# A change to a kernel

A Trainium2 kernel in Tile for eight cores. Each change is traced through the code before it is run; then its result is given, and at the end why.

## The inputs

From the reference program:

~~~python
kernel_name = 'mk_sandwich_d1_jaxref_r4_da72ca'
_drawn_inputs = setup_float32
def setup_float32(seed: int=0):
    np.random.seed(seed)
    _w = jnp.asarray
    def _L0_attn_setup():
        import jax, jax.numpy as jnp
        import numpy as np
        DIM = 256
        DIM_HEAD = 64
        HEADS = DIM // DIM_HEAD
        B, N = (2, 512)
        LN_EPS = 1e-05
        RMS_EPS = 1e-08
        def _rmsnorm(x, gamma):
            d = x.shape[-1]
            norm = jnp.linalg.norm(x, axis=-1, keepdims=True) * d ** (-0.5)
            return x / jnp.maximum(norm, RMS_EPS) * gamma
        def _layernorm(x, gamma, beta):
            mu = jnp.mean(x, axis=-1, keepdims=True)
            var = jnp.var(x, axis=-1, keepdims=True)
            return (x - mu) * jax.lax.rsqrt(var + LN_EPS) * gamma + beta
        key = jax.random.key(0)
        ks = jax.random.split(key, 8)
        s = DIM ** (-0.5)
        return {'x': jax.random.normal(ks[0], (B, N, DIM), dtype=jnp.float32), 'ln_gamma': jnp.ones((DIM,), jnp.float32), 'ln_beta': jnp.zeros((DIM,), jnp.float32), 'q_gamma': jnp.ones((DIM_HEAD,), jnp.float32), 'k_gamma': jnp.ones((DIM_HEAD,), jnp.float32), 'w_q': jax.random.normal(ks[1], (DIM, DIM), jnp.float32) * s, 'w_k': jax.random.normal(ks[2], (DIM, DIM), jnp.float32) * s, 'w_v': jax.random.normal(ks[3], (DIM, DIM), jnp.float32) * s, 'w_o': jax.random.normal(ks[4], (DIM, DIM), jnp.float32) * s, 'b_o': jnp.zeros((DIM,), jnp.float32)}
    _L0_attn_in = _L0_attn_setup()
    def _L0_ffn_setup():
        import jax, jax.numpy as jnp
        import numpy as np
        B, S, H, E = (2, 2048, 256, 8)
        SCALE = 0.5
        key = jax.random.key(0)
        k1, k2 = jax.random.split(key)
        x = jax.random.normal(k1, (B, S, H), dtype=jnp.float32)
        gate_w = jax.random.normal(k2, (E, H), dtype=jnp.float32) * 0.02
        coeff = SCALE * (1.0 + 0.05 * jnp.arange(E, dtype=jnp.float32))
        expert_w = coeff[:, None, None] * jnp.eye(H, dtype=jnp.float32)
        return {'x': x, 'gate_w': gate_w, 'expert_w': expert_w}
    _L0_ffn_in = _L0_ffn_setup()
    _d = {'L0_attn_x': _L0_attn_in['x'], 'L0_attn_ln_gamma': _L0_attn_in['ln_gamma'], 'L0_attn_ln_beta': _L0_attn_in['ln_beta'], 'L0_attn_q_gamma': _L0_attn_in['q_gamma'], 'L0_attn_k_gamma': _L0_attn_in['k_gamma'], 'L0_attn_w_q': _L0_attn_in['w_q'], 'L0_attn_w_k': _L0_attn_in['w_k'], 'L0_attn_w_v': _L0_attn_in['w_v'], 'L0_attn_w_o': _L0_attn_in['w_o'], 'L0_attn_b_o': _L0_attn_in['b_o'], 'L0_ffn_gate_w': _L0_ffn_in['gate_w'], 'L0_ffn_expert_w': _L0_ffn_in['expert_w']}
    _x0 = _d['L0_attn_x']
    _d['L0_attn_x'] = jax.random.normal(jax.random.fold_in(jax.random.key(0), 1), (2, 2048, 256), dtype=_x0.dtype)
    del _x0
    return _d
def setup_float32(seed=0):
    import zlib
    import numpy as np
    out = dict(_drawn_inputs(seed))
    spreads = {'L0_attn_ln_gamma': (1.0, 0.2),
     'L0_attn_ln_beta': (0.0, 0.1),
     'L0_attn_q_gamma': (1.0, 0.2),
     'L0_attn_k_gamma': (1.0, 0.2),
     'L0_attn_b_o': (0.0, 0.1)}
    factors = {}
    for name, (base, spread) in spreads.items():
        noise = np.random.default_rng([zlib.crc32(name.encode()), seed]).standard_normal(out[name].shape)
        drawn = base * np.exp(spread * noise) if base else spread * noise
        out[name] = jnp.asarray(drawn.astype(out[name].dtype))
    for name, factor in factors.items():
        out[name] = (out[name] * factor).astype(out[name].dtype)
    return out
def setup_inputs():
    return {k: jnp.asarray(v).astype(jnp.bfloat16) for k, v in setup_float32(0).items()}
~~~

## The kernel

This version passes the check below. Parts that the changes do not touch are left out, as marked.

~~~python
import numpy as np
from concourse import mybir
import concourse.bass as bass
from concourse.libnrt import (
    PhysicalAddress,
    get_dma_mask_from_physical,
    logical_to_physical_core_id,
)
F32 = mybir.dt.float32
BF = mybir.dt.bfloat16
U32 = mybir.dt.uint32
AF = mybir.ActivationFunctionType
ALU = mybir.AluOpType
POOL = mybir.EngineType.Pool
SP = mybir.EngineType.SP
P = 128
EPS = 1e-5
NT = 4
NH = 4
DH = 64
VW = NH * (DH + 1)
NE = 8
TAIL = ((3, "P1"), (1, "E0"), (2, "8o"), (3, "P2"), (2, "8a"), (1, "E5"), (0, "F1"), (2, "P7"), (3, "P3"), (2, "8b"),
        (3, "P4"), (0, "F2"), (1, "E7"), (3, "P5"), (0, "F3"), (2, "E1"), (3, "P6"), (1, "F1"), (2, "E7"), (3, "8o"), (1, "F2"),
        (3, "8a"), (1, "F3"), (2, "F1"), (3, "P7"), (2, "F2"), (3, "8b"), (2, "F3"), (3, "E7"), (3, "F1"), (3, "F2"), (3, "F3"))
SMAX = 60.0
def input_shard_spec():
    return {"L0_attn_x": ("core_a", ("core_b", "hbm"), None)}
def _engines(ps, pd, taken, want):
    free = get_dma_mask_from_physical(ps, pd) & ~taken
    mine = [e for e in range(16) if free >> e & 1][:want]
    assert len(mine) == want
    return sum(1 << e for e in mine)
def _constants():
    import ml_dtypes
    gsel = np.zeros((8, 4, P))
    for j in range(4):
        for hh in range(2):
            gsel[2 * j + hh, j, hh * 64:(hh + 1) * 64] = 1.0
    b = ml_dtypes.bfloat16
    return np.eye(P).astype(b), gsel.reshape(8, -1).astype(b)
def kernel(tc, ins, outs):
    nc = tc.nc
# ... lines 44 to 46 left out
    with ExitStack() as es:
        sb = es.enter_context(tc.tile_pool(name="sb", bufs=1))
        wk = es.enter_context(tc.tile_pool(name="wk", bufs=2))
        ps = es.enter_context(tc.tile_pool(name="ps", bufs=1, space=bass.MemoryType.PSUM))
        KW = 2 * 256
        VC = 2 * VW
        def kvtile(name):
            return sb.tile([P, KW + VC], BF, name=name)
        def kview(t):
            return t[:, 0:KW].rearrange("p (m k) -> p m k", m=2)
        def vview(t):
            return t[:, KW:KW + VC].rearrange("p (t h d) -> p t h d", t=2, h=NH)
        own = [kvtile(f"own{c}") for c in range(2)]
        remote = [[kvtile(f"rem{c}{i}") for i in range(3)] for c in range(2)]
        G = [sb.tile([P, 8, 256], BF, name=f"G{i}") for i in range(NT)]
        G2 = sb.tile([P, 8, NT, 256], BF, name="Gx")
        x_sb = sb.tile([P, NT, 256], BF, name="x_sb")
        wqkv = sb.tile([P, 3, 2, 256], BF, name="wqkv")
        ident_t = sb.tile([P, P], BF, name="ident")
        ident = ident_t[:]
        gsel = sb.tile([P, 4, P], BF, name="gsel")
        sel = sb.tile([P, 4, P], BF, name="sel")
        e0_t = sb.tile([P, P], BF, name="e0")
        e0 = e0_t[:]
        iota = sb.tile([P, NE, P], BF, name="iota")
        gb = sb.tile([4, P], BF, name="gb")
        gbf = sb.tile([P, 4], F32, name="gbf")
        qkg = sb.tile([8, 2, DH], BF, name="qkg")
        wo = sb.tile([P, 2, 256], BF, name="wo")
        gw = sb.tile([P, 256], BF, name="gw")
        bo = sb.tile([P, 256], BF, name="bo")
        ew = sb.tile([P, NE, 2, 256], BF, name="ew")
        eps2 = sb.tile([P, 1], F32, name="eps2")
        eps1 = sb.tile([P, 1], F32, name="eps1")
        rn = sb.tile([P, 512], BF, name="rn")
        mhalf = sb.tile([P, 4], F32, name="mhalf")
        cen = sb.tile([P, 2, 256], BF, name="cen")
        xc = sb.tile([P, NT, 256], F32, name="xc")
# ... lines 85 to 88 left out
        def wview(n):
            return ins[n].rearrange("(o p) i -> p o i", p=P)
# ... lines 91 to 134 left out
        wu = ps.tile([P, 512], F32, name="wu", tag="m", bufs=3)
        def warm(n, tag):
            w_ = ps.tile([P, 512], F32, name="wu", tag=tag, bufs=3 if tag == "m" else 1)
            for _ in range(n):
                nc.tensor.matmul(w_[:], lhsT=ident, rhs=sel[:].rearrange("p j c -> p (j c)"), start=True, stop=True)
        for _ in range(9):
            nc.tensor.matmul(wu[:], lhsT=rn[:, 0:128], rhs=rn[:], start=True, stop=True)
        def mtile(dt=F32):
            n = 512 if dt == F32 else 1024
            return ps.tile([P, n], dt, name="m", tag="m", bufs=3)
        z = sb.tile([P, NT, 256], BF, name="z")
        xnT = sb.tile([P, 2, 512], BF, name="xnT")
        qT = sb.tile([P, 2, 512], BF, name="qT")
        wqkT = sb.tile([P, 2, 512], BF, name="wqkT")
        wvT = sb.tile([P, 2, 256], BF, name="wvT")
        mv = sb.tile([P, NT, 2], F32, name="mv")
        lv = sb.tile([P, NT], F32, name="lv")
        rs = sb.tile([P, NT], F32, name="rs")
        nc.vector.memset(cen[:], -1.0 / 256)
        def stats01(c):
            for t in (2 * c, 2 * c + 1):
                st = wk.tile([P, 6], F32, name="st")
                nc.vector.bn_stats(st[:], x_sb[:, t, :])
                nc.vector.bn_aggr(mv[:, t, :], st[:])
        def rstd0(c):
            s = slice(2 * c, 2 * c + 2)
            nc.scalar.activation(lv[:, s], mv[:, s, 1], AF.Ln, scale=1.0 + EPS, bias=eps2[:])
            nc.scalar.activation(rs[:, s], lv[:, s], AF.Exp, scale=-0.5)
        def zmul(c):
            for t in (2 * c, 2 * c + 1):
                nc.vector.tensor_scalar(z[:, t, :], x_sb[:, t, :], mv[:, t, 0:1], rs[:, t:t + 1],
                                        op0=ALU.subtract, op1=ALU.mult)
        def ztrans(c):
            tp = [mtile(BF) for _ in range(2)]
            for i in range(2):
                for d in range(2):
                    nc.tensor.transpose(tp[i][:, d * 128:(d + 1) * 128],
                                        z[:, 2 * c + d, i * 128:(i + 1) * 128], ident)
            return tp
        def chunk(c):
            return slice(c * 256, (c + 1) * 256)
        def proj1(c, w):
            o = ps.tile([P, 2, 256], F32, name="proj", tag="m" if w else "O", bufs=3 if w else 1)
            for j in range(2):
                for i in range(2):
                    nc.tensor.matmul(o[:, j, :], lhsT=wqkT[:, i, (2 * w + j) * 128:(2 * w + j + 1) * 128],
                                     rhs=xnT[:, i, chunk(c)], start=(i == 0), stop=(i == 1))
            return o
        def vproj(c):
            vv = mtile()
            for d in range(2):
                for i in range(2):
                    nc.tensor.matmul(vv[:, d * 256:(d + 1) * 256],
                                     lhsT=xnT[:, i, (2 * c + d) * 128:(2 * c + d + 1) * 128], rhs=wvT[:, i, :],
                                     start=(i == 0), stop=(i == 1))
            return vv
        def vevac(c, vv, eng):
            o = vview(own[c])[:, :, :, 0:DH]
            i_ = vv[:].rearrange("p (t h d) -> p t h d", t=2, h=NH)
            if eng == "act":
                nc.scalar.copy(o, i_)
            else:
                nc.vector.tensor_copy(o, i_)
        def selmm(sq):
            ss = mtile()
            for n, j in enumerate((2, 3, 0, 1)):
                nc.tensor.matmul(ss[:, 0:256], lhsT=sel[:, j, :], rhs=sq[:, j, :], start=(n == 0), stop=(n == 3))
            return ss
        def clamp(ss):
            sc = wk.tile([8, 256], F32, name="sc")
            nc.vector.tensor_scalar(sc[:], ss[0:8, 0:256], 64.0 * 1e-16, None, op0=ALU.max)
            return sc
        def rnorm(c, sc):
            ls = wk.tile([8, 256], F32, name="ls")
            nc.scalar.activation(ls[:], sc[:], AF.Ln)
            nc.scalar.activation(rn[0:8, chunk(c)], ls[:], AF.Exp, scale=-0.5)
        def gselmm(c):
            rep = ps.tile([P, 4, 256], F32, name="rep", tag="S", bufs=2)
            for j in (2, 3, 0, 1):
                nc.tensor.matmul(rep[:, j, :], lhsT=gsel[:, j, :], rhs=rn[:, chunk(c)], start=True, stop=True)
            return rep
        sqs, qks = {}, {}
        for c_ in range(2):
            sqs[c_] = wk.tile([P, 4, 256], BF, name="sq")
            qks[c_] = wk.tile([P, 4, 256], BF, name="qks")
        def square(c, w, o):
            nc.scalar.activation(sqs[c][:, 2 * w:2 * w + 2, :], o[:], AF.Square)
        def evac(c, w, o):
            nc.vector.tensor_copy(qks[c][:, 2 * w:2 * w + 2, :], o[:])
        def mults(c, qk, rep):
            nc.vector.tensor_tensor(kview(own[c]), qk[:, 2:4, :], rep[:, 2:4, :], op=ALU.mult)
            nc.vector.tensor_tensor(qT[:, :, chunk(c)], qk[:, 0:2, :], rep[:, 0:2, :], op=ALU.mult)
        def xnevac(c, tp):
            nc.scalar.activation(xnT[:, 0, chunk(c)], tp[0][:, 0:256], AF.Identity, scale=gbf[:, 0:1], bias=gbf[:, 2:3])
            nc.vector.tensor_scalar(xnT[:, 1, chunk(c)], tp[1][:, 0:256], gbf[:, 1:2], gbf[:, 3:4],
                                    op0=ALU.mult, op1=ALU.add)
        def wtrans(ws):
            pt = ps.tile([P, 2, 2, 128], BF, name="pt", tag="S" if ws < 2 else "O", bufs=2 if ws < 2 else 1)
            for i in range(2):
                for o in range(2):
                    nc.tensor.transpose(pt[:, i, o, :], wqkv[:, ws, o, i * 128:(i + 1) * 128], ident)
            return pt
        wT4 = wqkT[:].rearrange("p i (w c) -> p i w c", w=2)
        def fold(pt):
            return pt[:].rearrange("p i o k -> p i (o k)")
# ... lines 240 to 261 left out
        gq8 = sb.tile([8, DH], F32, name="gq8")
# ... lines 263 to 286 left out
        def exchange(c):
            src, dst = own[c], remote[c]
            for arm in tc.SwitchCoreId([POOL], n=256):
                lg = arm.logical
                base4 = lg - lg % 4
                me = lg % 4
                ps_ = int(arm) % 128
                def transfer(d, taken, want, sem):
                    pd = logical_to_physical_core_id(base4 + (me ^ d), arm.node_id_4, trn_type="TRN2")
                    pa = PhysicalAddress.from_phys(pd)
                    return bass.RemoteDMATransfer(
                        dma_engine_mask=_engines(ps_, pd, taken, want), srcs=[src[:]],
                        dsts=[bass.Dst(dst[d - 1][:], rid=pa.rid, pnc=pa.pnc, write_sem=sem.sem)])
                cc.remote_dma_fused([transfer(1, 0, 16, sem_kv[c][0])], local_sem=sem_kvs[c][0])
                cc.remote_dma_fused([transfer(2, 0xff00, 8, sem_kv[c][1]), transfer(3, 0x00ff, 8, sem_kv[c][1])],
                                    local_sem=sem_kvs[c][1])
            cc.wait_inc(sem_kv[c][0], 16, acquire=[dst[0][:]])
            cc.wait_inc(sem_kv[c][1], 16, acquire=[d[:] for d in dst[1:]])
# ... lines 305 to 311 left out
        for t, chunks in runs:
            left = sum(len(c) for u, c in runs if u == t) - seen.get(t, 0) - len(chunks)
            for n, kv in enumerate(chunks):
                end = None
                if n == len(chunks) - 1:
                    end = "final" if left == 0 else "add" if t in seen else "park"
                steps.append((t, kv, n == 0, end, t in seen))
            seen[t] = seen.get(t, 0) + len(chunks)
        oloc = [sb.tile([P, NH, DH + 1], F32, name=f"oloc{t}") for t in range(NT)]
        NS = len(steps)
        Sb, PPb, Ob = {}, {}, [None]
        def qk_mm(n):
            t, pair = steps[n][0:2]
            S = ps.tile([P, 2, 2, 2, 128], F32, name="S", tag="S", bufs=2)
            kt = kview(pair)
            for j in range(2):
                for m in range(2):
                    for r in range(2):
                        rows = slice(r * 64, (r + 1) * 64)
                        nc.tensor.matmul(S[:, r, j, m, :], lhsT=kt[rows, m, j * 128:(j + 1) * 128],
                                         rhs=qT[rows, m, t * 128:(t + 1) * 128], start=True, stop=True)
            Sb[n] = S
        def expo(n):
            pp = wk.tile([P, 2, 2, 2, 128], BF, name="pp", bufs=4)
            nc.scalar.activation(pp[:], Sb.pop(n)[:], AF.Exp)
            PPb[n] = pp
        def pv_mm(n):
            t, pair, first, end, parked = steps[n]
            pp = PPb.pop(n)
            if first:
                Ob[0] = ps.tile([P, 512], F32, name="O", tag="O")
            O = Ob[0]
            vt = vview(pair)
            for j in range(2):
                for h in range(NH):
                    nc.tensor.matmul(O[:, h * 65:(h + 1) * 65], lhsT=pp[:, h % 2, j, h // 2, :],
                                     rhs=vt[:, j, h, :], start=(first and j == 0 and h == 0),
                                     stop=(end is not None and j == 1 and h == 3), skip_group_check=True)
            Ov = O[:, 0:VW].rearrange("p (h d) -> p h d", h=NH)
            if end == "park":
                nc.vector.tensor_copy(oloc[t][:], Ov)
            elif end == "add":
                nc.vector.tensor_tensor(oloc[t][:], oloc[t][:], Ov, op=ALU.add)
            elif end == "final":
                g = ffn(t, O, oloc[t] if parked else None)
                bg.append([next(g) + 1, g, t])
        woT = sb.tile([P, 2, 256], BF, name="woT")
        ewT = sb.tile([P, NE, 2, 256], BF, name="ewT")
        gwT = sb.tile([P, 2, 8], BF, name="gwT")
        def prep():
            st = wk.tile([1, 6], F32, name="bst")
            nc.vector.bn_stats(st[:], bo[0:1, :])
            bmv = wk.tile([1, 2], F32, name="bmv")
            nc.vector.bn_aggr(bmv[:], st[:])
            nc.vector.tensor_scalar(bo[0:1, :], bo[0:1, :], bmv[:, 0:1], None, op0=ALU.subtract)
            tp = mtile(BF)
            for i in range(2):
                nc.tensor.transpose(tp[:, i * 128:(i + 1) * 128], gw[:, i * 128:(i + 1) * 128], ident)
            bound()
            nc.vector.tensor_copy(gwT[:], tp[:, 0:256].rearrange("p (i k) -> p i k", i=2)[:, :, 0:8])
            yield 1
            for i in range(2):
                tp = mtile()
                for o in range(2):
                    nc.tensor.matmul(tp[:, 0:256], lhsT=wo[:, o, i * 128:(i + 1) * 128], rhs=cen[:, o, :],
                                     start=(o == 0), stop=(o == 1))
                nc.vector.tensor_copy(woT[:, i, :], tp[:, 0:256])
                yield 1
            for e in range(NE):
                tp = mtile(BF)
                for i in range(2):
                    for o in range(2):
                        c = (i * 2 + o) * 128
                        nc.tensor.transpose(tp[:, c:c + 128], ew[:, e, o, i * 128:(i + 1) * 128], ident)
                nc.vector.tensor_copy(ewT[:, e], tp[:, 0:512].rearrange("p (i k) -> p i k", i=2))
                yield 1
        g2_ = sb.tile([8, DH], F32, name="gg2")
        gm8 = sb.tile([8, 8], F32, name="gm8")
        safe_t = sb.tile([8, 1], mybir.dt.int32, name="safe")
        def bound():
            nc.vector.tensor_tensor(g2_[:], gq8[:], gq8[:], op=ALU.mult)
            nc.vector.max(gm8[:], g2_[:])
            nc.vector.tensor_scalar(safe_t[:], gm8[:, 0:1], SMAX * SMAX, None, op0=ALU.is_le)
        done = [False]
        names = ["P0", "P1", "P2", "P3", "P4", "P5", "P6", "P7", "8o", "8a", "8b"] + [f"E{e}" for e in range(NE)] + ["F1", "F2", "F3"]
        gaps = [[1, 1, 1, 2, 1, 0, 1, 1, 1, 1, 1] + [1, 1, 2, 1, 1, 1, 1] + [99] * 4,
                [2, 1, 1, 2, 1, 1, 0, 1, 1, 1, 99] + [99] * 11,
                [1, 1, 1, 2, 1, 1, 99] + [99] * 15,
                [99] * 22]
        def ffn(t, oa, ol, dst=None):
            dst = G[t][:, 0, :] if dst is None else dst
            gap = iter(gaps[t])
            def cp(o, i):
                if done[0]:
                    nc.scalar.copy(o, i)
                else:
                    nc.vector.tensor_copy(o, i)
            def rstd(src, eps, name):
                r = wk.tile([P, 1], F32, name=name + "r")
                if done[0]:
                    junk = wk.tile([P, 256], BF, name="junk")
                    ss_ = wk.tile([P, 1], F32, name=name + "q")
                    nc.scalar.activation(junk[:], src, AF.Square, accum_out=ss_[:])
                    l = wk.tile([P, 1], F32, name=name + "l")
                    nc.scalar.activation(l[:], ss_[:], AF.Ln, scale=1.0 / 256, bias=eps1[:] if eps is None else eps)
                    nc.scalar.activation(r[:], l[:], AF.Exp, scale=-0.5)
                    return r
                st = wk.tile([P, 6], F32, name=name + "s")
                nc.vector.bn_stats(st[:], src)
                mv_ = wk.tile([P, 2], F32, name=name + "m")
                nc.vector.bn_aggr(mv_[:], st[:])
                v = wk.tile([P, 1], F32, name=name + "v")
                nc.vector.tensor_scalar(v[:], mv_[:, 1:2], EPS if eps is None else eps, None, op0=ALU.add)
                nc.gpsimd.tensor_tensor(r[:], v[:], mhalf[:, 0:1], op=ALU.pow)
                return r
            t2 = oa[:, 0:VW].rearrange("p (h d) -> p h d", h=NH)
            if ol is not None:
                oav, t2 = t2, wk.tile([P, NH, DH + 1], F32, name="t2")
                nc.vector.tensor_tensor(t2[:], oav, ol[:], op=ALU.add)
            rec = wk.tile([P, NH, 1], F32, name="rec")
            nc.vector.reciprocal(rec[:], t2[:, :, DH:DH + 1])
            on = wk.tile([P, NH, DH], BF, name="on")
            nc.vector.tensor_tensor(on[:], t2[:, :, 0:DH], rec[:].to_broadcast([P, NH, DH]), op=ALU.mult)
            yield next(gap)
            def bias():
                y_ = mtile()
                nc.tensor.matmul(y_[:, 0:256], lhsT=e0, rhs=bo[:], start=True, stop=False)
                return y_
            y = bias() if done[0] else None
            tp = mtile(BF)
            onf = on[:].rearrange("p h d -> p (h d)")
            for i in range(2):
                nc.tensor.transpose(tp[:, i * 128:(i + 1) * 128], onf[:, i * 128:(i + 1) * 128], ident)
            oT = wk.tile([P, 2, 128], BF, name="oT")
            cp(oT[:], tp[:, 0:256].rearrange("p (i k) -> p i k", i=2))
            yield next(gap)
            y = y or bias()
            for i in range(2):
                nc.tensor.matmul(y[:, 0:256], lhsT=oT[:, i, :], rhs=woT[:, i, :], start=False, stop=(i == 1))
            r1 = rstd(y[:, 0:256], None, "ya")
            yield next(gap)
            x2 = wk.tile([P, 256], BF, name="x2", bufs=4)
            nc.vector.scalar_tensor_tensor(x2[:], y[:, 0:256], r1[:], xc[:, t, :], op0=ALU.mult, op1=ALU.add)
            yield next(gap)
            tp = mtile(BF)
            for i in range(2):
                nc.tensor.transpose(tp[:, i * 128:(i + 1) * 128], x2[:, i * 128:(i + 1) * 128], ident)
            x2T = wk.tile([P, 2, 128], BF, name="x2T", bufs=3)
            cp(x2T[:], tp[:, 0:256].rearrange("p (i k) -> p i k", i=2))
            yield next(gap)
            sc = mtile()
            for i in range(2):
                nc.tensor.matmul(sc[:, 0:8], lhsT=x2T[:, i, :], rhs=gwT[:, i, :], start=(i == 0), stop=(i == 1))
            m8 = wk.tile([P, 8], F32, name="m8")
            nc.vector.max(m8[:], sc[:, 0:8])
            i8 = wk.tile([P, 8], U32, name="i8")
            nc.vector.max_index(i8[:], m8[:], sc[:, 0:8])
            ix = wk.tile([P, 1], BF, name="ix")
            nc.vector.tensor_copy(ix[:], i8[:, 0:1])
            yield next(gap)
            we = wk.tile([P, 1], F32, name="we", bufs=4)
            ir = wk.tile([P, 1, 128], BF, name="ir")
            def row_scale():
                if done[0]:
                    junk = wk.tile([P, 256], BF, name="junk")
                    ss_ = wk.tile([P, 1], F32, name="zq")
                    nc.scalar.activation(junk[:], x2[:], AF.Square, accum_out=ss_[:])
                    nc.gpsimd.tensor_scalar(we[:], ss_[:], EPS / 256, EPS * EPS, op0=ALU.mult, op1=ALU.add)
                    return
                st = wk.tile([P, 6], F32, name="zs")
                nc.vector.bn_stats(st[:], x2[:])
                mv2 = wk.tile([P, 2], F32, name="zm")
                nc.vector.bn_aggr(mv2[:], st[:])
                nc.vector.tensor_scalar(we[:], mv2[:, 1:2], EPS, EPS, op0=ALU.add, op1=ALU.mult)
            def spread():
                rp = mtile()
                nc.tensor.matmul(rp[:, 0:128], lhsT=ix[:].to_broadcast([P, P]), rhs=ident, start=True, stop=True)
                cp(ir[:, 0, :], rp[:, 0:128])
            a = wk.tile([P, 256], F32, name="a", bufs=4)
            nc.gpsimd.tensor_scalar(a[:], x2[:], mv[:, t, 0:1], None, op0=ALU.add)
            for piece in (spread, row_scale) if done[0] or t == 2 else (row_scale, spread):
                piece()
                yield next(gap)
            oh = wk.tile([P, NE, 1, 128], BF, name="oh", bufs=3)
            mx = wk.tile([P, 2, NE, 128], BF, name="mx", bufs=3)
            last = t == NT - 1
            halves = (slice(0, 4), slice(4, 8))
            def hot(e):
                nc.vector.tensor_tensor(oh[:, e, 0, :], ir[:].to_broadcast([P, e.stop - e.start, 128]), iota[:, e, :],
                                        op=ALU.is_equal)
            def mask(i, e):
                nc.vector.tensor_tensor(mx[:, i, e, :], oh[:, e, 0, :],
                                        x2T[:, i:i + 1, :].to_broadcast([P, e.stop - e.start, 128]), op=ALU.mult)
            if last:
                hot(halves[0])
                yield next(gap)
                mask(0, halves[0])
                mask(1, halves[0])
                yield next(gap)
                hot(halves[1])
                mask(0, halves[1])
                mask(1, halves[1])
                yield next(gap)
                order = [(i, e) for h in halves for i in range(2) for e in range(h.start, h.stop)]
            else:
                hot(slice(0, 8))
                yield next(gap)
                for i in range(2):
                    mask(i, slice(0, 8))
                    yield next(gap)
                order = [(i, e) for i in range(2) for e in range(NE)]
            tag = (None, "O", "S", "S")[t]
            y = ps.tile([P, 512], F32, name="yt", tag=tag, bufs=2 if tag == "S" else 1) if done[0] and tag else mtile()
            for i in range(2):
                nc.tensor.matmul(y[:, i * 128:(i + 1) * 128], lhsT=x2T[:, i, :], rhs=ident, start=(i == 0), stop=False,
                                 skip_group_check=True)
            for k, (i, e) in enumerate(order):
                nc.tensor.matmul(y[:, 0:256], lhsT=mx[:, i, e, :], rhs=ewT[:, e, i, :], start=False,
                                 stop=(k == 2 * NE - 1), skip_group_check=True)
                if k % 2:
                    yield next(gap)
            st = wk.tile([P, 6], F32, name="was")
            nc.vector.bn_stats(st[:], y[:, 0:256])
            mv3 = wk.tile([P, 2], F32, name="wam")
            nc.vector.bn_aggr(mv3[:], st[:])
            r3 = wk.tile([P, 1], F32, name="war")
            l = wk.tile([P, 1], F32, name="wal")
            nc.scalar.activation(l[:], mv3[:, 1:2], AF.Ln, bias=we[:])
            nc.scalar.activation(r3[:], l[:], AF.Exp, scale=-0.5)
            u = wk.tile([P, 256], F32, name="u", bufs=3)
            yield next(gap)
            if last:
                nc.vector.tensor_scalar(u[:], y[:, 0:256], mv3[:, 0:1], None, op0=ALU.subtract)
                yield next(gap)
                nc.vector.scalar_tensor_tensor(dst, u[:], r3[:], a[:], op0=ALU.mult, op1=ALU.add)
            else:
                nm = wk.tile([P, 1], F32, name="nm")
                nc.gpsimd.tensor_scalar(nm[:], mv3[:, 0:1], r3[:], -1.0, op0=ALU.mult, op1=ALU.mult)
                nc.scalar.activation(u[:], y[:, 0:256], AF.Identity, scale=r3[:], bias=nm[:])
                yield next(gap)
                nc.gpsimd.tensor_tensor(dst, u[:], a[:], op=ALU.add)
        def send(t):
            ov = out[:, :, :].flatten_outer_dims().rearrange("(r t p) f -> t p r f", r=8, t=NT)
            final = t == NT - 1
            if final:
                for c_ in range(2):
                    for d_ in range(2):
                        cc.wait_inc(sem_kvs[c_][d_], 16, acquire_for_writing=[own[c_][:]], block_collective=True)
            for arm in tc.SwitchCoreId([POOL, SP], n=256):
                lg = arm.logical
                me = lg % 8
                if me == 0:
                    if final:
                        cc.wait_inc(sem_g[t], 16 + 2 * 8, acquire=[G[t][:, 0:4]])
                        nc.sync.dma_start(out=ov[t][:, 0:4], in_=G[t][:, 0:4])
                        cc.wait_inc(sem_gh, 4 * 8, acquire=[G[t][:, 4:8]])
                        nc.sync.dma_start(out=ov[t][:, 4:8], in_=G[t][:, 4:8])
                    else:
                        cc.wait_inc(sem_g[t], 16 + 6 * 8, acquire=[G[t][:]])
                        nc.sync.dma_start(out=ov[t], in_=G[t][:])
                else:
                    pd = logical_to_physical_core_id(lg - me, arm.node_id_4, trn_type="TRN2")
                    ps_ = int(arm) % 128
                    pa = PhysicalAddress.from_phys(pd)
                    nq = 16 if me == 1 else 8
                    cc.remote_dma_fused([bass.RemoteDMATransfer(
                        dma_engine_mask=_engines(ps_, pd, 0, nq), srcs=[G[t][:, 0, :]],
                        dsts=[bass.Dst(G[t][:, me, :], rid=pa.rid, pnc=pa.pnc, write_sem=(sem_gh if final and me >= 4 else sem_g[t]).sem)])],
                        local_sem=sem_gs[t])
                    if final:
                        for t_ in range(NT):
                            cc.wait_inc(sem_gs[t_], nq, acquire_for_writing=[G[t_][:, 0, :]], block_collective=True)
        pos = [1] * NT
        bg = []
        def pump():
            for it in bg:
                it[0] -= 1
            for it in sorted(bg[::-1], key=lambda i: i[2] is None or names[pos[i[2]]] not in ("P3", "8o", "8a", "8b")):
                while it[0] == 0:
                    it[0] = next(it[1], None)
                    if it[2] is not None:
                        pos[it[2]] += 1
                if it[0] is None:
                    bg.remove(it)
                    if it[2] is not None:
                        send(it[2])
        exchange(0)
        qk_mm(0)
        expo(0)
# ... lines 601 to 609 left out
        exchange(1)
        for t in range(NT):
            nc.gpsimd.tensor_scalar(xc[:, t, :], x_sb[:, t, :], mv[:, t, 0:1], None, op0=ALU.subtract)
        pv_mm(0)
        bg.append([1, prep(), None])
        for n in range(2, NS):
            if n == 2:
                qk_mm(2)
            expo(n)
            if n + 1 < NS:
                qk_mm(n + 1)
            pv_mm(n - 1)
            pump()
        done[0] = True
        pv_mm(NS - 1)
        safe = nc.values_load(safe_t[0:1, 0:1], min_val=0, max_val=1)
        left = {it[2]: it[1] for it in bg}
        def upto(t, name):
            while t in left and names.index(name) >= pos[t]:
                pos[t] += 1
                if next(left[t], None) is None:
                    del left[t]
                    send(t)
        for t, name in TAIL:
            upto(t, name)
        def exact(t):
            kvs = own + rem
            O = ps.tile([P, 512], F32, name="O", tag="O")
            def scores(n, rows, m):
                S = mtile()
                for d in range(2):
                    nc.tensor.matmul(S[:, d * 256:(d + 1) * 256], lhsT=qT[rows, m, t * 128:(t + 1) * 128],
                                     rhs=kview(kvs[n + d])[rows, m, :], start=True, stop=True)
                return S
            for h in range(NH):
                rows, m = slice(h % 2 * 64, h % 2 * 64 + 64), h // 2
                xm = wk.tile([P, 4], F32, name="xm")
                for n in range(0, 8, 2):
                    S = scores(n, rows, m)
                    nc.vector.tensor_reduce(xm[:, n // 2:n // 2 + 1], S[:], axis=mybir.AxisListType.X, op=ALU.max)
                nb = wk.tile([P, 1], F32, name="nb")
                nc.vector.tensor_reduce(nb[:], xm[:], axis=mybir.AxisListType.X, op=ALU.max)
                nc.vector.tensor_scalar(nb[:], nb[:], -1.0, None, op0=ALU.mult)
                for n in range(0, 8, 2):
                    S = scores(n, rows, m)
                    pr = wk.tile([P, 512], BF, name="pr")
# ... lines 656 to 659 left out
                    pT = wk.tile([P, 4, 128], BF, name="pT")
                    nc.vector.tensor_copy(pT[:], tp[:, 0:512].rearrange("p (j q) -> p j q", j=4))
                    for j in range(4):
                        nc.tensor.matmul(O[:, h * 65:(h + 1) * 65], lhsT=pT[:, j, :],
                                         rhs=vview(kvs[n + j // 2])[:, j % 2, h, :],
                                         start=(h == 0 and n == 0 and j == 0), stop=(h == NH - 1 and n == 6 and j == 3),
                                         skip_group_check=True)
            for _ in ffn(t, O, None, G2[:, 0, t, :]):
                pass
        with tc.If(safe < 1):
            for t in range(NT):
                exact(t)
            ov = out[:, :, :].flatten_outer_dims().rearrange("(r t p) f -> t p r f", r=8, t=NT)
            for arm in tc.SwitchCoreId([POOL, SP], n=256):
                lg = arm.logical
                me = lg % 8
                if me == 0:
                    cc.wait_inc(sem_g2, 16 + 6 * 8, acquire=[G2[:]])
                    for t in range(NT):
                        nc.sync.dma_start(out=ov[t], in_=G2[:, :, t, :])
                else:
                    pd = logical_to_physical_core_id(lg - me, arm.node_id_4, trn_type="TRN2")
                    ps_ = int(arm) % 128
                    pa = PhysicalAddress.from_phys(pd)
                    nq = 16 if me == 1 else 8
                    cc.remote_dma_fused([bass.RemoteDMATransfer(
                        dma_engine_mask=_engines(ps_, pd, 0, nq), srcs=[G2[:, 0]],
                        dsts=[bass.Dst(G2[:, me], rid=pa.rid, pnc=pa.pnc, write_sem=sem_g2.sem)])],
                        local_sem=sem_gs2)
                    cc.wait_inc(sem_gs2, nq, acquire_for_writing=[G2[:, 0]], block_collective=True)
~~~

## The check

Each version is built for the chip and then run in the instruction-level simulator with its race detector on. The run must end, and the outputs must be finite and agree with the reference within bounds. A version can fail by a data race, a semaphore race, a deadlock, NaN or inf, wrong values, a read of memory that it has not written, or a refusal by the build. The simulator fills memory that was never written with NaN and refuses most reads of bytes that still belong to an earlier tile. Tile gives a tile its slot at its first write; tiles of one tag take their slots in the order in which the code first writes them, while other ready work may be reordered; a deadlock over slots is found when the kernel is built.

## Change 1, to the kernel above

~~~diff
--- before.py
+++ after.py
@@ -23,6 +23,7 @@
 TAIL = ((3, "P1"), (1, "E0"), (2, "8o"), (3, "P2"), (2, "8a"), (1, "E5"), (0, "F1"), (2, "P7"), (3, "P3"), (2, "8b"),
         (3, "P4"), (0, "F2"), (1, "E7"), (3, "P5"), (0, "F3"), (2, "E1"), (3, "P6"), (1, "F1"), (2, "E7"), (3, "8o"), (1, "F2"),
         (3, "8a"), (1, "F3"), (2, "F1"), (3, "P7"), (2, "F2"), (3, "8b"), (2, "F3"), (3, "E7"), (3, "F1"), (3, "F2"), (3, "F3"))
+SLACK = .4
 SMAX = 60.0
 def input_shard_spec():
     return {"L0_attn_x": ("core_a", ("core_b", "hbm"), None)}
@@ -354,7 +355,9 @@
                 nc.vector.tensor_tensor(oloc[t][:], oloc[t][:], Ov, op=ALU.add)
             elif end == "final":
                 g = ffn(t, O, oloc[t] if parked else None)
-                bg.append([next(g) + 1, g, t])
+                next(g)
+                bg[t] = g
+                rdy[t] = run_ops([(DVEc, .34)] * parked + [(DVEc, .23), (DVEc, .34)], clk[PEc] + LAT)
         woT = sb.tile([P, 2, 256], BF, name="woT")
         ewT = sb.tile([P, NE, 2, 256], BF, name="ewT")
         gwT = sb.tile([P, 2, 8], BF, name="gwT")
@@ -369,14 +372,14 @@
                 nc.tensor.transpose(tp[:, i * 128:(i + 1) * 128], gw[:, i * 128:(i + 1) * 128], ident)
             bound()
             nc.vector.tensor_copy(gwT[:], tp[:, 0:256].rearrange("p (i k) -> p i k", i=2)[:, :, 0:8])
-            yield 1
+            yield
             for i in range(2):
                 tp = mtile()
                 for o in range(2):
                     nc.tensor.matmul(tp[:, 0:256], lhsT=wo[:, o, i * 128:(i + 1) * 128], rhs=cen[:, o, :],
                                      start=(o == 0), stop=(o == 1))
                 nc.vector.tensor_copy(woT[:, i, :], tp[:, 0:256])
-                yield 1
+                yield
             for e in range(NE):
                 tp = mtile(BF)
                 for i in range(2):
@@ -384,7 +387,7 @@
                         c = (i * 2 + o) * 128
                         nc.tensor.transpose(tp[:, c:c + 128], ew[:, e, o, i * 128:(i + 1) * 128], ident)
                 nc.vector.tensor_copy(ewT[:, e], tp[:, 0:512].rearrange("p (i k) -> p i k", i=2))
-                yield 1
+                yield
         g2_ = sb.tile([8, DH], F32, name="gg2")
         gm8 = sb.tile([8, 8], F32, name="gm8")
         safe_t = sb.tile([8, 1], mybir.dt.int32, name="safe")
@@ -394,13 +397,17 @@
             nc.vector.tensor_scalar(safe_t[:], gm8[:, 0:1], SMAX * SMAX, None, op0=ALU.is_le)
         done = [False]
         names = ["P0", "P1", "P2", "P3", "P4", "P5", "P6", "P7", "8o", "8a", "8b"] + [f"E{e}" for e in range(NE)] + ["F1", "F2", "F3"]
-        gaps = [[1, 1, 1, 2, 1, 0, 1, 1, 1, 1, 1] + [1, 1, 2, 1, 1, 1, 1] + [99] * 4,
-                [2, 1, 1, 2, 1, 1, 0, 1, 1, 1, 99] + [99] * 11,
-                [1, 1, 1, 2, 1, 1, 99] + [99] * 15,
-                [99] * 22]
+        PEc, ACTc, DVEc, PLc = range(4)
+        cost = {"P1": [(PEc, .13), (DVEc, .2)], "P2": [(PEc, .39), (DVEc, .54), (PLc, .66)], "P3": [(DVEc, .4)],
+                "P4": [(PEc, .13), (DVEc, .2), (PLc, .9)], "P5": [(PEc, .05), (DVEc, .75)],
+                "P6": [(PEc, .07), (DVEc, .2)], "P7": [(PLc, .15)],
+                "8o": [(DVEc, .6)], "8a": [(DVEc, .6)], "8b": [(DVEc, .6)], "gw": [(PEc, .13), (DVEc, 1.0)],
+                "wo": [(PEc, .26), (DVEc, .3)], "ew": [(PEc, .27), (DVEc, .34)]}
+        for e in range(NE):
+            cost[f"E{e}"] = [(PEc, .26 if e else .4)]
+        prep_names = ["gw", "wo", "wo"] + ["ew"] * NE + ["end"]
         def ffn(t, oa, ol, dst=None):
             dst = G[t][:, 0, :] if dst is None else dst
-            gap = iter(gaps[t])
             def cp(o, i):
                 if done[0]:
                     nc.scalar.copy(o, i)
@@ -421,7 +428,7 @@
                 mv_ = wk.tile([P, 2], F32, name=name + "m")
                 nc.vector.bn_aggr(mv_[:], st[:])
                 v = wk.tile([P, 1], F32, name=name + "v")
-                nc.vector.tensor_scalar(v[:], mv_[:, 1:2], EPS if eps is None else eps, None, op0=ALU.add)
+                nc.gpsimd.tensor_scalar(v[:], mv_[:, 1:2], EPS if eps is None else eps, None, op0=ALU.add)
                 nc.gpsimd.tensor_tensor(r[:], v[:], mhalf[:, 0:1], op=ALU.pow)
                 return r
             t2 = oa[:, 0:VW].rearrange("p (h d) -> p h d", h=NH)
@@ -432,7 +439,7 @@
             nc.vector.reciprocal(rec[:], t2[:, :, DH:DH + 1])
             on = wk.tile([P, NH, DH], BF, name="on")
             nc.vector.tensor_tensor(on[:], t2[:, :, 0:DH], rec[:].to_broadcast([P, NH, DH]), op=ALU.mult)
-            yield next(gap)
+            yield
             def bias():
                 y_ = mtile()
                 nc.tensor.matmul(y_[:, 0:256], lhsT=e0, rhs=bo[:], start=True, stop=False)
@@ -444,54 +451,57 @@
                 nc.tensor.transpose(tp[:, i * 128:(i + 1) * 128], onf[:, i * 128:(i + 1) * 128], ident)
             oT = wk.tile([P, 2, 128], BF, name="oT")
             cp(oT[:], tp[:, 0:256].rearrange("p (i k) -> p i k", i=2))
-            yield next(gap)
+            yield
             y = y or bias()
             for i in range(2):
                 nc.tensor.matmul(y[:, 0:256], lhsT=oT[:, i, :], rhs=woT[:, i, :], start=False, stop=(i == 1))
             r1 = rstd(y[:, 0:256], None, "ya")
-            yield next(gap)
+            yield
             x2 = wk.tile([P, 256], BF, name="x2", bufs=4)
             nc.vector.scalar_tensor_tensor(x2[:], y[:, 0:256], r1[:], xc[:, t, :], op0=ALU.mult, op1=ALU.add)
-            yield next(gap)
+            yield
             tp = mtile(BF)
             for i in range(2):
                 nc.tensor.transpose(tp[:, i * 128:(i + 1) * 128], x2[:, i * 128:(i + 1) * 128], ident)
             x2T = wk.tile([P, 2, 128], BF, name="x2T", bufs=3)
             cp(x2T[:], tp[:, 0:256].rearrange("p (i k) -> p i k", i=2))
-            yield next(gap)
+            yield
             sc = mtile()
             for i in range(2):
                 nc.tensor.matmul(sc[:, 0:8], lhsT=x2T[:, i, :], rhs=gwT[:, i, :], start=(i == 0), stop=(i == 1))
             m8 = wk.tile([P, 8], F32, name="m8")
+            i8 = wk.tile([P, 8], U32, name="i8")
+            ix = wk.tile([P, 1], BF, name="ix")
+            mv2 = None if done[0] else wk.tile([P, 2], F32, name="zm", bufs=4)
             nc.vector.max(m8[:], sc[:, 0:8])
-            i8 = wk.tile([P, 8], U32, name="i8")
+            if mv2 is not None:
+                st = wk.tile([P, 6], F32, name="zs")
+                nc.vector.bn_stats(st[:], x2[:])
             nc.vector.max_index(i8[:], m8[:], sc[:, 0:8])
-            ix = wk.tile([P, 1], BF, name="ix")
+            if mv2 is not None:
+                nc.vector.bn_aggr(mv2[:], st[:])
             nc.vector.tensor_copy(ix[:], i8[:, 0:1])
-            yield next(gap)
+            yield
             we = wk.tile([P, 1], F32, name="we", bufs=4)
             ir = wk.tile([P, 1, 128], BF, name="ir")
             def row_scale():
-                if done[0]:
-                    junk = wk.tile([P, 256], BF, name="junk")
-                    ss_ = wk.tile([P, 1], F32, name="zq")
-                    nc.scalar.activation(junk[:], x2[:], AF.Square, accum_out=ss_[:])
-                    nc.gpsimd.tensor_scalar(we[:], ss_[:], EPS / 256, EPS * EPS, op0=ALU.mult, op1=ALU.add)
+                if mv2 is not None:
+                    nc.gpsimd.tensor_scalar(we[:], mv2[:, 1:2], EPS, EPS, op0=ALU.add, op1=ALU.mult)
                     return
-                st = wk.tile([P, 6], F32, name="zs")
-                nc.vector.bn_stats(st[:], x2[:])
-                mv2 = wk.tile([P, 2], F32, name="zm")
-                nc.vector.bn_aggr(mv2[:], st[:])
-                nc.vector.tensor_scalar(we[:], mv2[:, 1:2], EPS, EPS, op0=ALU.add, op1=ALU.mult)
+                junk = wk.tile([P, 256], BF, name="junk")
+                ss_ = wk.tile([P, 1], F32, name="zq")
+                nc.scalar.activation(junk[:], x2[:], AF.Square, accum_out=ss_[:])
+                nc.gpsimd.tensor_scalar(we[:], ss_[:], EPS / 256, EPS * EPS, op0=ALU.mult, op1=ALU.add)
             def spread():
                 rp = mtile()
                 nc.tensor.matmul(rp[:, 0:128], lhsT=ix[:].to_broadcast([P, P]), rhs=ident, start=True, stop=True)
                 cp(ir[:, 0, :], rp[:, 0:128])
             a = wk.tile([P, 256], F32, name="a", bufs=4)
             nc.gpsimd.tensor_scalar(a[:], x2[:], mv[:, t, 0:1], None, op0=ALU.add)
-            for piece in (spread, row_scale) if done[0] or t == 2 else (row_scale, spread):
-                piece()
-                yield next(gap)
+            spread()
+            yield
+            row_scale()
+            yield
             oh = wk.tile([P, NE, 1, 128], BF, name="oh", bufs=3)
             mx = wk.tile([P, 2, NE, 128], BF, name="mx", bufs=3)
             last = t == NT - 1
@@ -504,21 +514,21 @@
                                         x2T[:, i:i + 1, :].to_broadcast([P, e.stop - e.start, 128]), op=ALU.mult)
             if last:
                 hot(halves[0])
-                yield next(gap)
+                yield
                 mask(0, halves[0])
                 mask(1, halves[0])
-                yield next(gap)
+                yield
                 hot(halves[1])
                 mask(0, halves[1])
                 mask(1, halves[1])
-                yield next(gap)
+                yield
                 order = [(i, e) for h in halves for i in range(2) for e in range(h.start, h.stop)]
             else:
                 hot(slice(0, 8))
-                yield next(gap)
+                yield
                 for i in range(2):
                     mask(i, slice(0, 8))
-                    yield next(gap)
+                    yield
                 order = [(i, e) for i in range(2) for e in range(NE)]
             tag = (None, "O", "S", "S")[t]
             y = ps.tile([P, 512], F32, name="yt", tag=tag, bufs=2 if tag == "S" else 1) if done[0] and tag else mtile()
@@ -529,7 +539,7 @@
                 nc.tensor.matmul(y[:, 0:256], lhsT=mx[:, i, e, :], rhs=ewT[:, e, i, :], start=False,
                                  stop=(k == 2 * NE - 1), skip_group_check=True)
                 if k % 2:
-                    yield next(gap)
+                    yield
             st = wk.tile([P, 6], F32, name="was")
             nc.vector.bn_stats(st[:], y[:, 0:256])
             mv3 = wk.tile([P, 2], F32, name="wam")
@@ -539,16 +549,16 @@
             nc.scalar.activation(l[:], mv3[:, 1:2], AF.Ln, bias=we[:])
             nc.scalar.activation(r3[:], l[:], AF.Exp, scale=-0.5)
             u = wk.tile([P, 256], F32, name="u", bufs=3)
-            yield next(gap)
+            yield
             if last:
                 nc.vector.tensor_scalar(u[:], y[:, 0:256], mv3[:, 0:1], None, op0=ALU.subtract)
-                yield next(gap)
+                yield
                 nc.vector.scalar_tensor_tensor(dst, u[:], r3[:], a[:], op0=ALU.mult, op1=ALU.add)
             else:
                 nm = wk.tile([P, 1], F32, name="nm")
                 nc.gpsimd.tensor_scalar(nm[:], mv3[:, 0:1], r3[:], -1.0, op0=ALU.mult, op1=ALU.mult)
                 nc.scalar.activation(u[:], y[:, 0:256], AF.Identity, scale=r3[:], bias=nm[:])
-                yield next(gap)
+                yield
                 nc.gpsimd.tensor_tensor(dst, u[:], a[:], op=ALU.add)
         def send(t):
             ov = out[:, :, :].flatten_outer_dims().rearrange("(r t p) f -> t p r f", r=8, t=NT)
@@ -582,19 +592,47 @@
                         for t_ in range(NT):
                             cc.wait_inc(sem_gs[t_], nq, acquire_for_writing=[G[t_][:, 0, :]], block_collective=True)
         pos = [1] * NT
-        bg = []
-        def pump():
-            for it in bg:
-                it[0] -= 1
-            for it in sorted(bg[::-1], key=lambda i: i[2] is None or names[pos[i[2]]] not in ("P3", "8o", "8a", "8b")):
-                while it[0] == 0:
-                    it[0] = next(it[1], None)
-                    if it[2] is not None:
-                        pos[it[2]] += 1
-                if it[0] is None:
-                    bg.remove(it)
-                    if it[2] is not None:
-                        send(it[2])
+        LAT = .16
+        pos = [1] * NT + [0]
+        bg, rdy, clk = {}, [0.0] * (NT + 1), [0.0] * 4
+        def run_ops(ops, at, c=None):
+            c = clk if c is None else c
+            for eng, d in ops:
+                c[eng] = max(c[eng], at) + d
+                at = c[eng] + LAT
+            return at
+        def piece(t):
+            return prep_names[pos[t]] if t == NT else names[pos[t]]
+        def held():
+            return sum(names[pos[t]] in ("P3",) or names[pos[t]][0] == "E" and names[pos[t]] != "E0" or names[pos[t]][0] == "F"
+                       for t in bg if t < NT)
+        def pump(until):
+            while True:
+                best = None
+                for t in bg:
+                    nm = piece(t)
+                    if nm not in cost or nm in ("P2", "E0") and held() >= 2:
+                        continue
+                    if t < NT and nm == "P2" and pos[NT] < 3 or nm == "P5" and pos[NT] < 1 or nm[0] == "E" and pos[NT] < 3 + NE:
+                        continue
+                    at, idle, c = rdy[t], 0.0, list(clk)
+                    for eng, d in cost[nm]:
+                        gap = max(0.0, at - max(c[eng], clk[PEc]))
+                        idle += gap * (3.0 if eng == PEc else 1.0 if eng == DVEc else 0.0)
+                        c[eng] = max(c[eng], at) + d
+                        at = c[eng] + LAT
+                    if cost[nm][0][0] == PEc and c[PEc] > until or c[DVEc] > until + 1.5 or idle > .45:
+                        continue
+                    rank = (nm[0] == "E", idle, -t)
+                    if best is None or rank < best[0]:
+                        best = (rank, t)
+                if best is None:
+                    return
+                t = best[1]; print("SCH", t, piece(t), [round(x,2) for x in clk], round(until,2))
+                rdy[t] = run_ops(cost[piece(t)], rdy[t]) if t < NT else run_ops(cost[piece(t)], 0.0) * 0
+                pos[t] += 1
+                if next(bg[t], 0) == 0:
+                    del bg[t]
         exchange(0)
         qk_mm(0)
         expo(0)
@@ -611,24 +649,30 @@
         for t in range(NT):
             nc.gpsimd.tensor_scalar(xc[:, t, :], x_sb[:, t, :], mv[:, t, 0:1], None, op0=ALU.subtract)
         pv_mm(0)
-        bg.append([1, prep(), None])
+        bg[NT] = prep()
+        clk[ACTc] = .9
+        qk_end, exp_end = 0.0, [0.0] * 2 + [.9]
         for n in range(2, NS):
             if n == 2:
                 qk_mm(2)
             expo(n)
+            clk[ACTc] = max(clk[ACTc], qk_end + .2) + .904
+            exp_end = exp_end[1:] + [clk[ACTc]]
             if n + 1 < NS:
                 qk_mm(n + 1)
+                clk[PEc] = max(clk[PEc], exp_end[1] + .13) + .31
+                qk_end = clk[PEc]
+            clk[PEc] = max(clk[PEc], exp_end[1] + .13) + .37
             pv_mm(n - 1)
-            pump()
+            print("SCH win", n); pump(exp_end[2] + SLACK)
         done[0] = True
         pv_mm(NS - 1)
         safe = nc.values_load(safe_t[0:1, 0:1], min_val=0, max_val=1)
-        left = {it[2]: it[1] for it in bg}
         def upto(t, name):
-            while t in left and names.index(name) >= pos[t]:
+            while t in bg and names.index(name) >= pos[t]:
                 pos[t] += 1
-                if next(left[t], None) is None:
-                    del left[t]
+                if next(bg[t], 0) == 0:
+                    del bg[t]
                     send(t)
         for t, name in TAIL:
             upto(t, name)
~~~

### Trace

**Step 1. The diff in order.**
- `SLACK = .4`: a host constant used by `pump`.
- `pv_mm`: `bg.append` becomes `bg[t] = g` plus a modelled `rdy[t]`. No chip instruction changes.
- `prep`: `yield 1` becomes `yield`. The instructions are the same.
- `gaps` is removed; `cost`, the engine indices and `prep_names` (12 entries) are added.
- `rstd`: the `+EPS` tensor_scalar moves from vector to gpsimd (`v`, `mv_`, tag "yav").
- `ffn` P5: `zs`/`zm` statistics move here, and `zm` gets bufs=4. P6 is now always `spread`, P7 `row_scale`.
- `row_scale`: the non-`done` branch runs on gpsimd and reads `mv2`.
- `pump`: a host-side greedy scheduler replaces the countdown. PSUM tag "m" (3 slots) is governed by `held()`.
- Main loop: clocks are updated and `pump(exp_end[2] + SLACK)` is called. `upto` reads `bg` instead of `left`.

**Step 2. Are the Python names and sentinels sound?** `pv_mm` uses `bg`, `rdy`, `run_ops`, `clk`, `LAT`. The first printed call is `pv_mm(0)`, after all of them are assigned. `[(DVEc, .34)] * parked` multiplies a list by a bool. Generators now yield None, and `next(bg[t], 0) == 0` is true only at exhaustion, since None == 0 is False. `pos = [1] * NT + [0]` replaces the earlier four-entry list before any use. `bg` is not mutated while it is iterated. This closes.

**Step 3. Do the names line up with the yields?** After P0 come P1, P2, P3, P4, P5, `spread`=P6, `row_scale`=P7, three mask pieces, then a yield at each odd k of 16 (E0 to E7), then F1, F2 and the fall-through F3. That is index 21, the last name. `upto(t, "F3")` loops while 21 >= pos, exhausts the generator, deletes it and calls `send(t)`. In `pump`, "F1" is not in `cost`, so no ffn ends there and no send is lost. The sends stay in the order 0, 1, 2, 3 given by TAIL.

**Step 4. Can a piece read `woT`, `gwT` or `ewT` before prep writes them?** In `pump`, P2 needs pos[4] >= 3 (gw, wo, wo), P5 needs >= 1, and E needs >= 11. Eleven `next` calls run all eleven bodies of `prep`; "end" has no cost, so prep merely stays suspended. The tail has no such guard, and TAIL never advances prep, so prep must finish in the loop.

By hand: n=2 gives ACT 1.804, PE 1.03+.31+.37=1.71, limit 2.204. gw takes PE to 1.84 and DVE to 3.0; wo takes PE to 2.10; the next wo would reach 2.36 and is refused. n=3: PE 2.78, limit 3.108, wo to 3.04. n=4: PE 3.72, limit 4.012, ew to 3.99. n=5: PE 4.67, and 4.94 > 4.916, so none. After that roughly one ew per window, with n=11 empty; the eighth comes at n=13 (PE 12.00, limit 12.148). An ew's idle is at most .27+.16=.43, under .45, so it is never barred by idle. The lines that fill `runs` are left out; with four tiles and eight kv chunks `NS` would be about 32, which leaves ample windows.

**Step 5. Can P2 starve?** With DVE idle, P2's gap is .39+.16=.55, above .45, so it is refused unless DVE is busy past PE+.10. A full window offers exp_end[1]+1.304 minus exp_end[1]+.81, that is .494 of PE. P1 plus P2 (.52) and ew plus P2 (.66) do not fit. So tile 0 may sit at P2. When tile 1's P0 arrives, `run_ops` moves DVE to PE+.73 or later; the P2 gap becomes 0 and .39 fits. Writing x for PE there: P2 ends DVE at x+1.27 and makes P3 ready at x+2.25. The next window fits tile 1's P1 (PE x+1.20, DVE x+1.56). In the window after, PE is x+1.88; P3 of tile 0 has gap .37 and goes, taking DVE to x+2.65, so tile 1's P2 goes too (PE x+2.27, limit x+2.302). The chain then feeds itself.

**Step 6. Would starvation be a fault?** If tiles 0, 1 and 2 all stood at P2 when `done` is set, "oT" (2 slots) would block tile 2's copy and its "m" tile, and tile 1's bias would wait: a cycle. Step 5 moves tiles 0 and 1 past P2 if finals fall in separate windows with tile 1's well before the end. The omitted `runs` lines decide that exactly; the old `gaps` rows (tile 0 spends about 19 windows, tile 1 about 11, tile 2 about 7) indicate it.

**Step 7. "m" slots inside the loop.** Long holders are y from P2 to P3 and y from E0 to F2. `held()` counts P3, E1 to E7 and F. P2 and E0 are refused at held >= 2, so at most two of three slots are held and one stays for the transients `tp`, `sc`, `rp`. Example: tile 0 at E3 and tile 1 at P3 gives held 2; tile 2 may run P1 (tp only, as `y` is None before `done`) but not P2.

**Step 8. "m" slots in the tail.** `(3, "P1")` takes a bias y and then tp. If tiles 0 and 1 already hold y in "m", tp is the fourth. Their remaining E matmuls, F1 and F2 need no new "m" tile, but the E matmuls are written after this tp on PE, whose order `tc.manual_schedule` fixes, so with both tiles past E0 in "m" there would be a cycle. If a holder is y of P2, its release is P3's vector instruction, needing only r1 and `xc`. Tile 1's E0 after `done` goes to "O", freed by tile 3's P0. Tile 3's `mx` needs tile 0's E7, and `(0, "F1")` precedes it in TAIL. Likely no cycle here.

**Step 9. Two-slot tags.** `ix` lives P5 to P6 and `ir` P6 to the hot pieces. A third `ix` write waits for an earlier spread; `sc` is already released by max_index. After `done`, a third `ir` copy holds `rp`, but the earlier hot piece needs no PSUM. `yar` lives P2 to P3, at most two by `held()`. `zm` has four slots for at most three users.

**Step 10. Are the moved operations legal and the same?** gpsimd reads `mv_`, `mv2`, writes `v`, `we`: all SBUF. The Trainium skill's PSUM page bars GpSimd from PSUM; y in PSUM is read by vector `bn_stats`, not by gpsimd. `v` is pow's input on the same engine, and the GPSIMD page warns consecutive Pool instructions are no barrier across cores; here both touch the same partitions, and Tile tracks the dependency. `mv2` is fixed at P5, so a tile crossing `done` uses the filled statistics; otherwise the `junk` branch writes `ss_` first. `st` in P5 is consumed before "was" rebinds it. The formula (var+EPS)*EPS is unchanged.

**Step 11. Weighing.** Semaphore lines are untouched, operands are legal, and every read has a writer. The one live risk is slot ordering at the tail, should the modelled schedule leave three tiles at P2. The riskiest new access is the E matmuls' read of `ewT`, closed by `nm[0] == "E" and pos[NT] < 3 + NE` together with prep's finish around n=13. The forecast is a pass, with a build-time deadlock as the main alternative.

Verdict before the run: it passes the check (chance of passing: 77 in 100).

### Result

The version passed the check.

## Why change 1 passed

A near version deadlocked:

~~~text
concourse.bass_interp.DeadlockException: Deadlock detected!
Tile oT_1947 (needed by I-1948, InstTensorCopy from kernel.py::415) is waiting for a slot of tag 'oT' (without tag= or offset=, a tile's tag is its name) of pool 'wk' (bufs=2); all of that tag's slots are held by oT_1697, oT_1785.
If the tiles on a line above must be live at the same time, raise bufs= for their tag or give some of them another tag.
Core 0, ins I-2036, InstBNStats from kernel.py::366 deadlocked waiting for instruction I-1948, InstTensorCopy from kernel.py::415 to start in instruction I-2036
[cut]
~~~

From that version to this one:

~~~diff
--- before.py
+++ after.py
@@ -402,5 +402,5 @@
                 "P4": [(PEc, .13), (DVEc, .2), (PLc, .9)], "P5": [(PEc, .05), (DVEc, .75)],
                 "P6": [(PEc, .07), (DVEc, .2)], "P7": [(PLc, .15)],
-                "8o": [(DVEc, .6)], "8a": [(DVEc, .6)], "8b": [(DVEc, .6)], "gw": [(PEc, .13), (DVEc, 1.4)],
+                "8o": [(DVEc, .6)], "8a": [(DVEc, .6)], "8b": [(DVEc, .6)], "gw": [(PEc, .13), (DVEc, 1.0)],
                 "wo": [(PEc, .26), (DVEc, .3)], "ew": [(PEc, .27), (DVEc, .34)]}
         for e in range(NE):
@@ -622,5 +622,5 @@
                         c[eng] = max(c[eng], at) + d
                         at = c[eng] + LAT
-                    if cost[nm][0][0] == PEc and c[PEc] > until or c[DVEc] > until + 1.0 or idle > .45:
+                    if cost[nm][0][0] == PEc and c[PEc] > until or c[DVEc] > until + 1.5 or idle > .45:
                         continue
                     rank = (nm[0] == "E", idle, -t)
~~~

The dangerous place is admission of prep's first piece, because `nm == "P2" and pos[NT] < 3` bars every P2 until prep has run three pieces, while P1 has no such guard. Each P1 takes one of two `oT` slots and only P2 reads it.

An ordinary window leaves at most .494 of PE time. "gw" ends the modelled DVE at PE + .13 + .16 + its cost. With cost 1.0 that is PE + 1.29, against PE + 1.994 from `c[DVEc] > until + 1.5`. At n=2 it is 3.0 against 3.704, so prep starts at once.

In the near version 1.4 gives PE + 1.69 against PE + 1.494, and "gw" is refused in every ordinary window. P1 pieces went ahead, and a third `oT` write found both slots held. The named `InstBNStats` at kernel.py::366 is, counted from the diff headers, `nc.vector.bn_stats(st[:], bo[0:1, :])` in `prep`. It came after the blocked copy, I-1948, and waits for it. Likely "gw" was admitted only in the final window, which has no `qk_mm` and offers .804. Counted the same way, kernel.py::415 is `nc.vector.tensor_copy(o, i)` under the `else` of `if done[0]:`, so the third P1 was issued before `done`.

The deciding rule, two slots held until their later readers run, comes from the code and the message.

On a chip. No chip run of this version is shown, and a pass in the simulator leaves that open.

The trace in hindsight. Step 4 decided it: "gw" runs at n=2 and prep needs no late window, though the DVE bound was never compared.

Step 5's figures are false from "PE+.73" on: "x+1.27", "x+2.25" and "DVE x+1.56" follow from it. Its claim that the P2 gap becomes 0 is true. `run_ops` adds LAT between the two operations, so for an unparked tile DVE reaches x+.89, P2 ends at x+1.43, P3 is ready at x+2.41, and tile 1's P1 takes DVE to x+1.63. "P3 of tile 0 has gap .37 and goes" becomes .53, refused in that window, and tile 1's P2 is refused too, at .55. So "tile 1's P2 goes too" is false there, and "The chain then feeds itself" was not shown.

Step 6 named the real hazard, three tiles at P2 with two `oT` slots; its release rested on left-out `runs` lines and the old `gaps`. The pass settles that the schedule avoids it.

To carry over. When a modelled cost or limit gates issue, check that every piece that others depend on fits an ordinary window, and count which pieces without that gate can fill the slots meanwhile.
